# A change to a kernel

A Trainium2 kernel in raw Bass. Each change is traced through the code before it is run; then its result is given, and at the end why.

## The inputs

From the reference program:

~~~python
kernel_name = 'mk_dlrm_tower_d1_rec_r8_7e560a'
~~~

The reference program's inputs, by name, type and shape:

~~~text
dense_ctx: float32 [512, 16]
ids: int32 [512, 32]
tbl_0: float32 [1250, 64]
tbl_1: float32 [12500, 64]
tbl_2: float32 [125000, 64]
tbl_3: float32 [12500, 64]
tbl_4: float32 [1000, 64]
tbl_5: float32 [1250, 64]
tbl_6: float32 [1000, 64]
tbl_7: float32 [1000, 64]
tbl_8: float32 [1250, 64]
tbl_9: float32 [12500, 64]
tbl_10: float32 [12500, 64]
tbl_11: float32 [1250, 64]
tbl_12: float32 [12500, 64]
tbl_13: float32 [125000, 64]
tbl_14: float32 [1000, 64]
tbl_15: float32 [125000, 64]
tbl_16: float32 [1000, 64]
tbl_17: float32 [12500, 64]
tbl_18: float32 [1000, 64]
tbl_19: float32 [12500, 64]
tbl_20: float32 [1000, 64]
tbl_21: float32 [12500, 64]
tbl_22: float32 [1250, 64]
tbl_23: float32 [1250, 64]
tbl_24: float32 [1000, 64]
tbl_25: float32 [1250, 64]
tbl_26: float32 [1000, 64]
tbl_27: float32 [1250, 64]
tbl_28: float32 [1000, 64]
tbl_29: float32 [1250, 64]
tbl_30: float32 [1000, 64]
tbl_31: float32 [1000, 64]
W_top1: float32 [512, 512]
b_top1: float32 [512]
W_top2: float32 [512, 256]
b_top2: float32 [256]
W_top3: float32 [256, 1]
L0_rec_W: float32 [496, 64, 64]
~~~

## The kernel

This version passes the check below.

~~~python
from contextlib import ExitStack
import numpy as np
import concourse.bass as bass
from concourse import mybir
ALU = mybir.AluOpType
ACT = mybir.ActivationFunctionType
AXIS = mybir.AxisListType
F32 = mybir.dt.float32
I32 = mybir.dt.int32
U32 = mybir.dt.uint32
B, F, D = 512, 32, 64
P = 128
H1, H2 = 512, 256
BT = B // P
NP = F // 2
BANK = 512
GU = 4
PARTS = BT
PB = P
HOT_FIELDS = [4, 6, 7, 14, 16, 18, 20, 24]
FIELDS = [f for f in range(F) if f not in HOT_FIELDS] + HOT_FIELDS
HOT_FROM = NP - len(HOT_FIELDS) // 2
HOT_ROWS, HOT_PER = 1024, 8
HOT_P = HOT_ROWS // HOT_PER
LOOKUPS = ([(j, k) for k in range(3) for j in (0, 1)] + [(2, k) for k in range(3)]
           + [(j, k) for k in (3, 4) for j in (0, 1, 2)] + [(3, k) for k in range(5)]
           + [(j, k) for k in (5, 6, 7) for j in range(4)])
def units(n, *ms):
    return [(n, m) for m in ms]
def strided(n, m):
    return [(n + k, m + k) for k in range(0, NP, 4)]
GROUPS = [
    [(n, None) for n in (1, 3, 5, 7)],
    [(n, None) for n in (9, 11, 13, 15)],
    units(14, 0, 1, 2, 3),
    units(15, 0, 1, 2, 3),
    units(4, 0, 1, 2, 3),
    units(5, 0, 1, 2, 3),
    strided(1, 0),
    units(6, 0, 1, 2, 3),
    strided(2, 0),
    units(7, 0, 1, 2, 3),
    units(14, 4, 5, 6, 7),
    units(15, 4, 5, 6, 7),
    units(8, 0, 1, 2, 3),
    units(8, 4, 5, 6, 7),
    units(9, 0, 1, 2, 3),
    units(9, 4, 5, 6, 7),
    units(10, 0, 1, 2, 3),
    strided(2, 1),
    units(10, 4, 5, 6, 7),
    strided(3, 0),
    units(11, 0, 1, 2, 3),
    units(11, 4, 5, 6, 7),
    units(14, 8, 9, 10, 11),
    units(15, 8, 9, 10, 11),
    units(12, 0, 1, 2, 3),
    units(12, 4, 5, 6, 7),
    units(12, 8, 9, 10, 11),
    units(13, 0, 1, 2, 3),
    units(13, 4, 5, 6, 7),
    units(13, 8, 9, 10, 11),
    strided(3, 1),
    strided(3, 2),
]
NG = len(GROUPS)
ORDER = [
    "h12-15 29A t8-11 22C 23A 1C 26C 2A r3 t0-3 27A 24C 3C 16C 14A 12C 20C 13A r4 t4-7 25A 21A 18C 11C 8C r2 15A "
    "5C 10A 30C 28C r2 6C 9A 7A 0C +t8-12 r2 31C 19C +26D r2 +t13-15 17C 4A",
    "22C 1C r2 29A 23A s1.26 10A r2 f0 t4-7 21A z0 28C 11C 15C r3 25A 18C 13C 9A 14A 7A r3 t0-3 3C 5C 0C 20D 31C "
    "r2 17C 4A 12C 8C r1 27A s1.20 6C 2A 30C r6 +t8-15 19C 24C +29A 16C",
    "r2 1C 23A 26D 25A r2 13A 21A f1 z1 22C 15A 18P s2.26 10A a0.0 a0.2 t0-7 2A 24C r1 31C 28D 16D 14A 9A r2 6C "
    "7A 30C 19C s2.28 a0.1 s2.16 a0.3 3C 20A 17C 8C r2 5C 12A 4A 11D +t8-15 r3 0C 27A",
    "26C 1C s2.11 r4 13A 22D 29A 23A f2 25A 21A 11P s3.22 18P z2 b0 t0-7 16D 15P 9A r2 14A 24P 10A 4A a1.3 5P 17C "
    "31C 20P 0C 27A r2 6C 3P 8C 19C 7A r2 30C 12P 2A 28D",
    "c0 r3 s3.16 a1.0 a1.2 a1.1 e3 y3 s3.28 b1 f3 d2 z3 a2.0 a2.1 c1 a2.2 a2.3 b2 c2",
]
def steps():
    out = []
    for part, line in enumerate(ORDER):
        for word in line.split():
            at = part + word.count("+")
            kind, rest = word.lstrip("+")[0], word.lstrip("+")[1:]
            if kind == "h":
                ends = [int(n) for n in rest.split("-")]
                out.append(("hot", at, ends[0], ends[-1] - ends[0] + 1))
            elif kind == "t":
                ends = [int(n) for n in rest.split("-")]
                out.append(("turn", at, ends[0], ends[-1] - ends[0] + 1))
            elif kind == "r":
                out.append(("reduce", int(rest)))
            elif kind == "s":
                out.append(("sum",) + tuple(int(n) for n in rest.split(".")))
            elif kind == "f":
                out.append(("fold", int(rest)))
            elif kind == "z":
                out.append(("z", int(rest)))
            elif kind in "eyd":
                out.append(({"e": "early fold", "y": "early z", "d": "early l1"}[kind], int(rest)))
            elif kind == "a":
                out.append(("l1",) + tuple(int(k) for k in rest.split(".")))
            elif kind in "bc":
                out.append((f"l{2 + (kind == 'c')}", int(rest)))
            else:
                out.append(("main", at, int(word[:-1]), word[-1]))
    return out
STEPS = steps()
WAY = {step[1:3]: step[3] for step in STEPS if step[0] == "main"}
SEQ = [step[:3] if step[0] == "main" else step for step in STEPS
       if step[0] in ("hot", "turn", "main", "l1", "l2", "l3")]
SLOT = {item: i for i, item in enumerate(SEQ)}
LEFT_BUFS = 3
LAST = PARTS - 1
LAST_SPAN = 2
def places():
    place, before = {}, {}
    free = list(range(LEFT_BUFS))
    had = [None] * LEFT_BUFS
    for step in STEPS:
        item = step[:3] if step[0] == "main" else step
        if step[0] == "early l1":
            place[step] = free.pop(0)
            before[step] = had[place[step]]
        elif step[:2] == ("l1", LAST_SPAN):
            place[item], before[item] = place["early l1", LAST_SPAN], None
        elif item in SLOT:
            s = free.pop(0)
            free.append(s)
            place[item], before[item] = s, had[s]
            had[s] = item
    return place, before
SLOT_OF, BEFORE = places()
TURN_OF = {(item[1], item[2] + i): item for item in SEQ if item[0] in ("turn", "hot") for i in range(item[3])}
MAINS = [item[1:] for item in SEQ if item[0] == "main"]
GOES = {way: [at for at in MAINS if WAY[at] == way] for way in "CADP"}
DVE_SUMS = [step[1:] for step in STEPS if step[0] == "sum"]
COLS_TO = [sum(p <= part for p, _ in GOES["C"]) for part in range(PARTS)]
NACT = [sum(p == part for p, _ in GOES["A"]) for part in range(PARTS)]
ACT_GROUPS = sorted({g for _, g in GOES["A"]}, key=lambda g: -sum(h == g for _, h in GOES["A"]))
assert all((part, g) in GOES["A"] for part in range(PARTS) for g in ACT_GROUPS[:NACT[part]])
W_ORDER = [g for part, g in MAINS if part == 0]
GATHERS = [
    [8, 9, 10, 11, 0, 1, 2, 3, 6, 7, 4, 5],
    [8, 9, 10, 11, 12, 13, 14, 15, 4, 5, 6, 7, 3, 0, 1, 2],
    [8, 9, 10, 11, 12, 13, 14, 15, 4, 5, 6, 7, 0, 1, 2, 3],
    [13, 14, 15, 8, 9, 10, 11, 12, 4, 5, 6, 7, 0, 1, 2, 3],
]
ROW_BUFS = 2
AT_ONCE = 8
PACE = 1.0
W_AHEAD = 8
def fetches():
    out = {}
    todo = [(part, n, h) for part in range(PARTS) for n in GATHERS[part] for h in range(2)][2 * AT_ONCE:]
    last = 0
    for k, (part, n, h) in enumerate(todo):
        free = max(MAINS.index((part - ROW_BUFS, g)) for g in range(NG)) if part >= ROW_BUFS else 0
        last = max(last, free, int(PACE * k))
        out.setdefault(MAINS[last], []).append((part, n, h))
    return out
INSIDE = [g for g in range(NG) if any(m is None for _, m in GROUPS[g])]
LATEST = [g for part, g in reversed(MAINS) if part == LAST and g not in ACT_GROUPS + INSIDE][:16 - len(ACT_GROUPS)]
FIRST = ACT_GROUPS + LATEST
SECOND = [g for g in range(NG) if g not in FIRST]
PLACE = {g: (c, q) for c, gs in enumerate([FIRST, SECOND]) for q, g in enumerate(gs)}
NZ = 4
def z_place(g, half, i, o):
    c, q = PLACE[g]
    return 32 * (2 * (i % 2) + half) + 2 * q + o, 2 * c + i // 2
FOLDED = [[k for k in range(NZ) if any(WAY[part, g] != "C" and PLACE[g][0] == k // 2 for g in range(NG))]
          for part in range(PARTS)]
EARLY = STEPS.index(("early fold", LAST))
assert all(step[0] != "main" or step[2] in FIRST for step in STEPS[EARLY:]) and 2 in FOLDED[LAST]
assert all(step[0] != "main" or step[1] < LAST or step[3] != "C" or step[2] in SECOND for step in STEPS[:EARLY])
STARTS = {next(at for at in GOES["C"] if at[0] == part): part for part in range(PARTS)}
LATE_COLS = [step[1:3] for step in STEPS[EARLY:] if step[0] == "main" and step[3] == "C"]
if LATE_COLS:
    STARTS[LATE_COLS[0]] = LAST + 1
COL_BUFS = 11
ACT_BUFS = 4
DVE_BUFS = 2
POOL_BUFS = 2
SPANS = [slice(0, 2 * PB), slice(2 * PB, 3 * PB), slice(3 * PB, 4 * PB)]
def moving_of(unit, half):
    n, m = unit
    if m is None:
        return n - 1 + half
    return n
def moved(n, m):
    return [n - 1, n] if m is None else [n]
def pair_index(i, j):
    return i * F - i * (i + 1) // 2 + (j - i - 1)
def step_of(group):
    units = [n if m is None else m for n, m in group]
    return units[1] - units[0]
def build(nc, a):
    ctx = ExitStack()
    with ctx:
        def sb(name, shape, dt=F32):
            return ctx.enter_context(nc.sbuf_tensor(name, shape, dt))
        def sem(name):
            return ctx.enter_context(nc.semaphore(name))
        ident = sb("ident", [P, P])
        selector = sb("selector", [P, 62])
        ids = sb("ids", [P, BT, F], I32)
        rows = sb("rows", [P, ROW_BUFS, NP, 2, D])
        xt = sb("xt", [P, 2, NP, PB])
        w = sb("w", [P, NG, GU, P])
        prod_col = sb("prod_col", [P, COL_BUFS, 2, GU, PB])
        prod_act = sb("prod_act", [P, ACT_BUFS, 16, D])
        prod_dve = sb("prod_dve", [P, DVE_BUFS, 16, D])
        sums = sb("sums", [P, 2, NZ * P])
        prod_pool = sb("prod_pool", [P, POOL_BUFS, 16, D])
        z = sb("z", [P, NZ, B])
        w1 = sb("w1", [P, NZ, H1])
        w2 = sb("w2", [P, H1 // P, H2])
        w3 = sb("w3", [P, H2 // P])
        b1 = sb("b1", [P, H1 // P])
        b2 = sb("b2", [P, H2 // P])
        h1 = sb("h1", [P, H1 // P, 2 * PB])
        h2 = sb("h2", [P, H2 // P, 2 * PB])
        y = sb("y", [P, B // 4])
        row_no = sb("row_no", [HOT_P, HOT_PER], I32)
        row_cast = sb("row_cast", [HOT_P, HOT_PER])
        hot_ids = sb("hot_ids", [P, len(HOT_FIELDS)], I32)
        hot_cast = sb("hot_cast", [P, len(HOT_FIELDS)])
        hot = prod_col[:HOT_P, :len(HOT_FIELDS)].rearrange("p c h u b -> p (c h u b)").rearrange("p (f k b) -> p f k b", k=HOT_PER, b=PB)
        hot_tables = [t[:HOT_P, i, :].rearrange("p (k d) -> p k d", d=D) for t, n in ((z, 2), (w1, NZ), (h1.rearrange("p (t c) b -> p t (c b)", t=2), 2)) for i in range(n)]
        left = ctx.enter_context(nc.psum_tensor("left", [P, LEFT_BUFS, 2 * BANK], F32))
        zsum = ctx.enter_context(nc.psum_tensor("zsum", [P, BANK], F32))
        spread_more = ctx.enter_context(nc.psum_tensor("spread_more", [P, BANK], F32))
        act_sums = spread_more
        ids_all = prod_act[:HOT_P, 0, :, :].rearrange("p e d -> p (e d)").rearrange("p (f b) -> p f b", b=PB)
        ids_loaded = sem("ids_loaded")
        later_ids_loaded = sem("later_ids_loaded")
        hot_ids_loaded = sem("hot_ids_loaded")
        tables_loaded = [sem(f"tables_loaded{n}") for n in range(HOT_FROM, NP)]
        row_no_ready = sem("row_no_ready")
        hot_casts = sem("hot_casts")
        ids_spread = sem("ids_spread")
        ids_copied = sem("ids_copied")
        hot_made = sem("hot_made")
        rows_loaded = [[sem(f"rows_loaded{s}_{n}") for n in range(NP)] for s in range(ROW_BUFS)]
        w_loaded = [sem(f"w_loaded{c}") for c in range(NG)]
        dense_zero = sem("dense_zero")
        dense_loaded = sem("dense_loaded")
        mlp_loaded = sem("mlp_loaded")
        ident_zero = sem("ident_zero")
        ident_ready = sem("ident_ready")
        selector_zero = sem("selector_zero")
        selector_ready = sem("selector_ready")
        left_done = sem("left_done")
        left_taken = sem("left_taken")
        reduce_done = sem("reduce_done")
        act_added = sem("act_added")
        act_copied = sem("act_copied")
        dve_summed = sem("dve_summed")
        pool_halved = sem("pool_halved")
        pool_summed = sem("pool_summed")
        sums_zero = sem("sums_zero")
        folded = sem("folded")
        z_done = sem("z_done")
        y_stored = sem("y_stored")
        def quarter(span):
            return slice(span.start // 4, span.stop // 4)
        def cols(part):
            return slice(PB * part, PB * part + PB)
        def slot(item):
            return left[:, SLOT_OF[item], :]
        def spread(i):
            return spreads(i // 4)[:, PB * (i % 4):PB * (i % 4) + PB]
        def spreads(half):
            return (zsum, spread_more)[half][:HOT_P, :]
        def zsums(pair):
            return zsum[:, 2 * PB * pair:2 * PB * pair + 2 * PB]
        def block_at(k):
            return BANK * (k // 2) + PB * (k % 2)
        def sums_of(part, g):
            c, q = PLACE[g]
            a = sums[:, part % 2, 2 * P * c:2 * P * c + 2 * P]
            return a.rearrange("p (u h r) -> p h u r", u=GU, h=2)[:, :, :, 2 * q:2 * q + 2]
        def gathers(part, n):
            return sum(p % ROW_BUFS == part % ROW_BUFS for p in range(part + 1)) - (
                n >= HOT_FROM and part % ROW_BUFS == 0)
        def count(order, part):
            return sum(p <= part for p, _ in order)
        def summed(part, g):
            way = WAY[part, g]
            if way == "A":
                return act_added, GOES["A"].index((part, g)) + 1
            if way == "P":
                return pool_summed, GOES["P"].index((part, g)) + 1
            return dve_summed, DVE_SUMS.index((part, g)) + 1
        block = ctx.enter_context(nc.Block())
        @block.sync
        def _(sp):
            sp.dma_start(ids[:, 0, :], a["ids"][:P, :]).then_inc(ids_loaded, 16)
            sp.dma_start(hot_ids[:], a["hot_ids"]).then_inc(hot_ids_loaded, 16)
            for i, f in enumerate(HOT_FIELDS):
                sp.dma_start(hot_tables[i], a[f"tbl_{f}"].rearrange("(p k) d -> p k d", k=HOT_PER)
                             ).then_inc(tables_loaded[i // 2], 16)
            sp.dma_start(ids[:, 1:, :], a["ids"][P:, :].rearrange("(t p) f -> p t f", p=P)).then_inc(later_ids_loaded, 16)
            for k, g in enumerate(W_ORDER):
                if k < W_AHEAD:
                    sp.wait_ge(rows_loaded[0][GATHERS[0][k // 2 + 1]], 32)
                else:
                    sp.wait_ge(left_taken, SLOT["main", 0, W_ORDER[k - W_AHEAD]] + 1)
                sp.dma_start(w[:, g, :, :], a["pair_w"][g]).then_inc(w_loaded[g], 16)
            sp.wait_ge(dense_zero, 1)
            for r, u in a["dense_rows"]:
                k = a["dense_rows"].index((r, u))
                sp.dma_start(z[r:r + 1, 2 + u, :], a["dense_t"][k:k + 1, :]).then_inc(dense_loaded, 16)
            sp.wait_ge(left_taken, max(SLOT[item] for item in SEQ if item[0] == "hot") + 1)
            for dst, name in ((w1, "w_top1"), (w2, "w_top2"), (w3, "w_top3"), (b1, "b_top1"), (b2, "b_top2")):
                sp.dma_start(dst[:], a[name]).then_inc(mlp_loaded, 16)
            for i, span in enumerate(SPANS):
                sp.wait_ge(left_taken, SLOT["l3", i] + 1)
                sp.dma_start(a["out"][span, :].rearrange("(q b) o -> q (b o)", q=4), y[::32, quarter(span)]).then_inc(y_stored, 16)
            sp.wait_ge(y_stored, 16 * len(SPANS))
        @block.gpsimd
        def _(pool):
            pool.memset(ident[:], 0.0).then_inc(ident_zero, 1)
            pool.wait_ge(ident_zero, 1)
            pool.affine_select(out=ident[:], in_=ident[:], compare_op=ALU.not_equal, fill=1.0, base=0,
                               pattern=[[-1, P]], channel_multiplier=1).then_inc(ident_ready, 1)
            pool.iota(row_no[:], pattern=[[1, HOT_PER]], base=0, channel_multiplier=HOT_PER).then_inc(row_no_ready, 1)
            pool.wait_ge(ids_loaded, 16)
            def fetch(part, n, h):
                f = FIELDS[2 * n + h]
                pool.indirect_dma_start(
                    out=rows[:, part % ROW_BUFS, n, h, :], out_offset=None,
                    in_=a[f"tbl_{f}"],
                    in_offset=bass.IndirectOffsetOnAxis(ap=ids[:, part, f:f + 1].bitcast(U32), axis=0),
                ).then_inc(rows_loaded[part % ROW_BUFS][n], 16)
            def add_halves(part, g):
                i = GOES["P"].index((part, g))
                prod = prod_pool[:, i % POOL_BUFS, :, :]
                width = D // 2
                halved = 5 * i
                while width > 1:
                    pool.tensor_tensor(prod[:, :, :width], prod[:, :, :width], prod[:, :, width:2 * width], ALU.add
                                       ).then_inc(pool_halved, 1)
                    halved += 1
                    pool.wait_ge(pool_halved, halved)
                    width //= 2
                if part >= 2:
                    pool.wait_ge(folded, part - 1)
                last = prod.rearrange("p (h u o) d -> p h u o d", h=2, o=2)
                pool.tensor_tensor(sums_of(part, g), last[:, :, :, :, 0], last[:, :, :, :, 1], ALU.add
                                   ).then_inc(pool_summed, 1)
            for n in GATHERS[0][:AT_ONCE]:
                for h in range(2):
                    fetch(0, n, h)
            pool.wait_ge(later_ids_loaded, 16)
            pool.wait_ge(sums_zero, 1)
            after = fetches()
            for part, g in MAINS:
                if WAY[part, g] == "P" or (part, g) in after:
                    pool.wait_ge(left_taken, SLOT["main", part, g] + 1)
                if WAY[part, g] == "P":
                    add_halves(part, g)
                for at in after.get((part, g), []):
                    fetch(*at)
        @block.scalar
        def _(act):
            act.wait_ge(selector_ready, 1)
            act.activation(y[:, :1], selector[:, :1], ACT.Copy)
            for half in range(2):
                act.wait_ge(ids_spread, 4 * half + 4)
                act.activation(ids_all[:, 4 * half:4 * half + 4, :], spreads(half).rearrange("p (f b) -> p f b", b=PB), ACT.Copy
                               ).then_inc(ids_copied, 1)
            act.wait_ge(sums_zero, 1)
            for part in range(PARTS):
                if part >= 2:
                    act.wait_ge(folded, part - 1)
                for j, g in enumerate(g for p, g in GOES["A"] if p == part):
                    act.wait_ge(left_taken, SLOT["main", part, g] + 1)
                    for e in range(16):
                        half, i, o = e // 8, e // 2 % 4, e % 2
                        k = 64 * i + 32 * half + 2 * PLACE[g][1] + o
                        p = prod_act[:, (sum(NACT[:part]) + j) % ACT_BUFS, e, :]
                        op = act.activation(p, p, ACT.Copy, accum_out=act_sums[:, 2 * P * (part % 2) + k:2 * P * (part % 2) + k + 1])
                    op.then_inc(act_added, 1)
                act.wait_ge(act_added, sum(NACT[:part + 1]))
                whole = act_sums[:, 2 * P * (part % 2):2 * P * (part % 2) + 2 * P].rearrange("p (s k) -> p s k", k=32)
                act.activation(sums[:, part % 2, :2 * P].rearrange("p (s k) -> p s k", k=32)[:, :, :2 * NACT[part]],
                               whole[:, :, :2 * NACT[part]], ACT.Copy).then_inc(act_copied, 1)
        @block.vector
        def _(dve):
            dve.memset(selector[:], 0.0).then_inc(selector_zero, 1)
            dve.wait_ge(selector_zero, 1)
            dve.memset(selector[0:D, 30:31], 1.0)
            dve.memset(selector[D:P, 31:32], 1.0).then_inc(selector_ready, 1)
            dve.wait_ge(row_no_ready, 1)
            dve.tensor_copy(row_cast[:], row_no[:]).then_inc(hot_casts, 1)
            dve.wait_ge(hot_ids_loaded, 16)
            dve.tensor_copy(hot_cast[:], hot_ids[:]).then_inc(hot_casts, 1)
            dve.memset(z[:, 2:, :], 0.0).then_inc(dense_zero, 1)
            dve.memset(sums[:], 0.0).then_inc(sums_zero, 1)
            dve.wait_ge(hot_casts, 2)
            dve.wait_ge(ids_copied, 2)
            for k in range(HOT_PER):
                dve.tensor_scalar(hot[:, :, k, :], ids_all, row_cast[:, k:k + 1], None, ALU.is_equal).then_inc(hot_made, 1)
            def take_hot(item):
                _, part, n, count = item
                dve.tensor_copy(xt[:, part, n:n + count, :], slot(item)[:, :PB * count].rearrange("p (n b) -> p n b", b=PB)
                                ).then_inc(left_taken, 1)
            def take_turned(item):
                _, part, n, count = item
                halves = slot(item).rearrange("p (h c) -> p h c", h=2)[:, :, :D * count]
                dve.tensor_copy(xt[:, part % 2, n:n + count, :].rearrange("p n (h b) -> p h n b", h=2),
                                halves.rearrange("p h (n b) -> p h n b", b=D)).then_inc(left_taken, 1)
            def take_row_group(item):
                _, part, g = item
                n, m = GROUPS[g][0]
                way = WAY[part, g]
                ring, bufs, order = {"A": (prod_act, ACT_BUFS, GOES["A"]), "D": (prod_dve, DVE_BUFS, GOES["D"]),
                                     "P": (prod_pool, POOL_BUFS, GOES["P"])}[way]
                i = order.index((part, g))
                if i >= bufs:
                    dve.wait_ge(*summed(*order[i - bufs]))
                out = ring[:, i % bufs, :, :]
                for k in range(m, m + GU):
                    if SLOT[TURN_OF[part, k]] > SLOT[item]:
                        dve.wait_ge(rows_loaded[part % ROW_BUFS][k], 32 * gathers(part, k))
                other = rows[:, part % ROW_BUFS, m:m + GU, :, :].rearrange("p m h d -> p (m h d)")
                dve.tensor_tensor(out.rearrange("p (h j) d -> p h (j d)", h=2),
                                  slot(item).rearrange("p (h j) -> p h j", h=2),
                                  other.unsqueeze(1).to_broadcast([P, 2, BANK]), ALU.mult).then_inc(left_taken, 1)
            def take_col_group(item):
                _, part, g = item
                c = GOES["C"].index((part, g))
                if c >= COL_BUFS:
                    dve.wait_ge(reduce_done, c - COL_BUFS + 1)
                turned = max(SLOT[TURN_OF[part, k]] for n, m in GROUPS[g] for k in moved(n, m))
                others = max([SLOT[TURN_OF[part, m]] for n, m in GROUPS[g] if m is not None], default=turned)
                if others > turned:
                    dve.wait_ge(left_taken, others + 1)
                out = prod_col[:, c % COL_BUFS, :, :, :]
                inp = slot(item).rearrange("p (h u b) -> p h u b", h=2, b=PB)
                n, m = GROUPS[g][0]
                if m is None:
                    other = xt[:, part % 2, n - 1:n - 1 + 2 * GU, :].rearrange("p (u h) b -> p h u b", h=2)
                else:
                    step = step_of(GROUPS[g])
                    other = xt[:, part % 2, m:m + (GU - 1) * step + 1:step, :].unsqueeze(1).to_broadcast([P, 2, GU, PB])
                op = dve.tensor_tensor(out, inp, other, ALU.mult)
                op.then_inc(left_taken, 1)
            def take_l1(item):
                _, i, k = item
                n = SPANS[i].stop - SPANS[i].start
                at = block_at(k) if i == LAST_SPAN else 0
                dve.tensor_scalar(h1[:, k, :n], slot(item)[:, at:at + n], b1[:, k:k + 1], 0.0, ALU.add, ALU.max
                                  ).then_inc(left_taken, 1)
            def take_l2(item):
                _, i = item
                n = SPANS[i].stop - SPANS[i].start
                for k in range(H2 // P):
                    op = dve.tensor_scalar(h2[:, k, :n], slot(item)[:, BANK * k:BANK * k + n], b2[:, k:k + 1], 0.0,
                                           ALU.add, ALU.max)
                op.then_inc(left_taken, 1)
            def take_l3(item):
                _, i = item
                n = SPANS[i].stop - SPANS[i].start
                dve.tensor_copy(y[:, quarter(SPANS[i])], slot(item)[:, :n // 4]).then_inc(left_taken, 1)
            def sum_rows(part, g):
                if DVE_SUMS[0] == (part, g):
                    dve.wait_ge(sums_zero, 1)
                if part >= 2:
                    dve.wait_ge(folded, part - 1)
                dve.wait_ge(left_taken, SLOT["main", part, g] + 1)
                prod = prod_dve[:, GOES["D"].index((part, g)) % DVE_BUFS, :, :]
                dve.tensor_reduce(sums_of(part, g), prod.rearrange("p (h u o) d -> p h u o d", h=2, o=2), AXIS.X, ALU.add
                                  ).then_inc(dve_summed, 1)
            def take_z(part):
                if part == 0:
                    dve.wait_ge(dense_loaded, 16 * NP)
                dve.wait_ge(folded, part + 1 + (part == LAST))
                op = dve.tensor_copy(z[:, :2, cols(part)], zsums(0).rearrange("p (c b) -> p c b", b=PB))
                if part < LAST:
                    op = take_z_inside(part)
                op.then_inc(z_done, 1)
            def take_z_inside(part):
                return dve.tensor_tensor(z[:, 2:, cols(part)], zsums(1).rearrange("p (c b) -> p c b", b=PB),
                                         z[:, 2:, cols(part)], ALU.add)
            for step in STEPS:
                kind = step[0]
                if kind in ("reduce", "fold", "early fold", "early l1"):
                    continue
                if kind == "early z":
                    dve.wait_ge(folded, LAST + 1)
                    take_z_inside(LAST).then_inc(z_done, 1)
                    continue
                if kind == "sum":
                    sum_rows(*step[1:])
                    continue
                if kind == "z":
                    take_z(step[1])
                    continue
                item = step[:3] if kind == "main" else step
                if item == ("l1", 0, 0):
                    dve.wait_ge(mlp_loaded, 80)
                both = item[:2] == ("l1", LAST_SPAN) and item[2] % 2 == 0
                dve.wait_ge(left_done, SLOT[item] + 1 + both)
                if kind == "hot":
                    take_hot(item)
                elif kind == "turn":
                    take_turned(item)
                elif kind == "l1":
                    take_l1(item)
                elif kind == "l2":
                    take_l2(item)
                elif kind == "l3":
                    take_l3(item)
                elif step[3] == "C":
                    take_col_group(item)
                else:
                    take_row_group(item)
        @block.tensor
        def _(pe):
            def spread_ids():
                pe.wait_ge(ident_ready, 1)
                for _ in range(6):
                    pe.matmul(slot(SEQ[0])[:, BANK:BANK + P], ident[:], ident[:], start=True, stop=True)
                pe.wait_ge(hot_casts, 2)
                for i in range(len(HOT_FIELDS)):
                    pe.matmul(spread(i), hot_cast[:, i:i + 1].to_broadcast([P, HOT_P]), ident[:], start=True, stop=True
                              ).then_inc(ids_spread, 1)
            def look_up(item):
                _, part, n, count = item
                made = 0
                for j, k in LOOKUPS:
                    if k == 0:
                        pe.wait_ge(tables_loaded[n + j - HOT_FROM], 32)
                    if k >= made:
                        made = k + 1
                        pe.wait_ge(hot_made, made)
                    for h in range(2):
                        i = 2 * (n + j - HOT_FROM) + h
                        mm = pe.matmul(slot(item)[D * h:D * h + D, PB * j:PB * j + PB], hot_tables[i][:, k, :],
                                       hot[:, i, k, :], start=(j, k) == LOOKUPS[0], stop=(j, k) == LOOKUPS[-1],
                                       tile_position=(0, D * h))
                mm.then_inc(left_done, 1)
            def turn(item):
                _, part, n, count = item
                for i in range(count):
                    pe.wait_ge(rows_loaded[part % ROW_BUFS][n + i], 32 * gathers(part, n + i))
                    for half in range(2):
                        own = slice(D * half, D * half + D)
                        mm = pe.transpose(slot(item)[:, BANK * half + D * i:BANK * half + D * i + D],
                                          rows[own, part % ROW_BUFS, n + i, :, :].rearrange("p h d -> p (h d)"),
                                          ident[own, own])
                mm.then_inc(left_done, 1)
            def row_group(item):
                _, part, g = item
                n = GROUPS[g][0][0]
                for half in range(2):
                    own = slice(D * half, D * half + D)
                    mm = pe.matmul(slot(item)[:, BANK * half:BANK * half + BANK], xt[own, part % 2, n, :],
                                   w[own, g, :, :], start=True, stop=True)
                mm.then_inc(left_done, 1)
            def col_group(item):
                _, part, g = item
                for i, unit in enumerate(GROUPS[g]):
                    for half in range(2):
                        own = slice(D * half, D * half + D)
                        col = BANK * half + PB * i
                        mm = pe.matmul(slot(item)[:, col:col + PB], w[own, g, i, :],
                                       xt[own, part % 2, moving_of(unit, half), :], start=True, stop=True)
                mm.then_inc(left_done, 1)
            def reduce(c):
                part, g = GOES["C"][c]
                pair, q = PLACE[g]
                pe.wait_ge(left_taken, SLOT["main", part, g] + 1)
                first = (part, g) in STARTS
                if STARTS.get((part, g)):
                    pe.wait_ge(z_done, STARTS[part, g])
                for half in range(2):
                    for odd in range(2):
                        s = 2 * odd + half
                        mm = pe.matmul(zsums(pair)[32 * s:32 * s + 32, :],
                                       selector[:, 30 - 2 * q:62 - 2 * q],
                                       prod_col[:, c % COL_BUFS, half, odd::2, :],
                                       start=first, stop=False, tile_position=(0, 32 * s))
                mm.then_inc(reduce_done, 1)
            def fold(part):
                pe.wait_ge(act_copied, part + 1)
                if count(DVE_SUMS, part):
                    pe.wait_ge(dve_summed, count(DVE_SUMS, part))
                if count(GOES["P"], part):
                    pe.wait_ge(pool_summed, count(GOES["P"], part))
                if part == LAST:
                    pe.wait_ge(z_done, LAST + 1)
                fold_chunks(part, [k for k in FOLDED[part] if part < LAST or k < 2], part == LAST and not LATE_COLS)
            def early_fold():
                pe.wait_ge(dve_summed, sum(step[0] == "sum" for step in STEPS[:EARLY]))
                pooled = sum(step[0] == "main" and step[3] == "P" for step in STEPS[:EARLY])
                if pooled:
                    pe.wait_ge(pool_summed, pooled)
                fold_chunks(LAST, [k for k in FOLDED[LAST] if k >= 2], False)
            def fold_chunks(part, chunks, start):
                for k in chunks:
                    mm = pe.matmul(zsums(k // 2)[:, PB * (k % 2):PB * (k % 2) + PB],
                                   sums[:, part % 2, P * k:P * k + P], ident[:],
                                   start=start and k == 0, stop=(k == chunks[-1]))
                mm.then_inc(folded, 1)
            def early_layer1():
                pe.wait_ge(mlp_loaded, 80)
                pe.wait_ge(z_done, LAST + 1)
                for k in range(H1 // P):
                    for c in (2, 3):
                        pe.matmul(slot(("early l1", LAST_SPAN))[:, block_at(k):block_at(k) + PB], w1[:, c, P * k:P * k + P],
                                  z[:, c, SPANS[LAST_SPAN]], start=(k % 2 == 0 and c == 2),
                                  stop=False)
            def layer1(item):
                _, i, k = item
                n = SPANS[i].stop - SPANS[i].start
                if i == LAST_SPAN:
                    pe.wait_ge(z_done, PARTS + 1)
                    for c in (0, 1):
                        mm = pe.matmul(slot(item)[:, block_at(k):block_at(k) + PB], w1[:, c, P * k:P * k + P], z[:, c, SPANS[i]],
                                       start=False, stop=(k % 2 == 1 and c == 1))
                else:
                    pe.wait_ge(mlp_loaded, 80)
                    pe.wait_ge(z_done, SPANS[i].stop // PB)
                    for c in range(NZ):
                        mm = pe.matmul(slot(item)[:, :n], w1[:, c, P * k:P * k + P], z[:, c, SPANS[i]],
                                       start=(c == 0), stop=(c == NZ - 1))
                mm.then_inc(left_done, 1)
            def layer2(item):
                _, i = item
                n = SPANS[i].stop - SPANS[i].start
                for k in range(H1 // P):
                    pe.wait_ge(left_taken, SLOT["l1", i, k] + 1)
                    for o in range(H2 // P):
                        mm = pe.matmul(slot(item)[:, BANK * o:BANK * o + n], w2[:, k, P * o:P * o + P], h1[:, k, :n],
                                       start=(k == 0), stop=(k == H1 // P - 1))
                mm.then_inc(left_done, 1)
            def layer3(item):
                _, i = item
                n = SPANS[i].stop - SPANS[i].start
                pe.wait_ge(left_taken, SLOT["l2", i] + 1)
                for k in range(H2 // P):
                    for q in range(4):
                        mm = pe.matmul(slot(item)[32 * q:32 * q + 32, :n // 4], w3[:, k:k + 1].to_broadcast([P, 32]),
                                       h2[:, k, n // 4 * q:n // 4 * q + n // 4],
                                       start=(k == 0), stop=(k == H2 // P - 1), tile_position=(0, 32 * q))
                mm.then_inc(left_done, 1)
            spread_ids()
            reduced = 0
            for step in STEPS:
                kind = step[0]
                if kind in ("sum", "z", "early z"):
                    continue
                if kind == "early fold":
                    early_fold()
                    continue
                if kind == "reduce":
                    for _ in range(step[1]):
                        reduce(reduced)
                        reduced += 1
                    continue
                if kind == "fold":
                    fold(step[1])
                    continue
                item = step[:3] if kind == "main" else step
                if BEFORE[item]:
                    pe.wait_ge(left_taken, SLOT[BEFORE[item]] + 1)
                if kind == "early l1":
                    early_layer1()
                    continue
                if kind == "hot":
                    look_up(item)
                elif kind == "turn":
                    turn(item)
                elif kind == "l1":
                    layer1(item)
                elif kind == "l2":
                    layer2(item)
                elif kind == "l3":
                    layer3(item)
                else:
                    _, part, g, way = step
                    pe.wait_ge(left_taken, max(SLOT[TURN_OF[part, k]] for n, m in GROUPS[g] for k in moved(n, m)) + 1)
                    if part == 0:
                        pe.wait_ge(w_loaded[g], 16)
                    if (part, g) == GOES["C"][0]:
                        pe.wait_ge(selector_ready, 1)
                    if way == "C":
                        col_group(item)
                    else:
                        row_group(item)
def kernel(**inputs):
    import concourse.bacc as bacc
    from concourse.bass_utils import run_bass_kernel_spmd
    w = np.asarray(inputs["L0_rec_W"])
    none = np.zeros((D, D), w.dtype)
    w_top1 = np.asarray(inputs["W_top1"])
    pair_w = np.zeros((NG, P, GU, P), w.dtype)
    row_of = np.zeros((P, NZ), np.int64)
    dense_at = {}
    for g, group in enumerate(GROUPS):
        for i, (n, m) in enumerate(group):
            for half in range(2):
                if m is None:
                    k = n - 1 + half
                    own, others = FIELDS[2 * k + half], [None, None]
                    others[1 - half] = FIELDS[2 * k + 1 - half]
                    place = [len(w) + k] * 2
                else:
                    own, others = FIELDS[2 * n + half], FIELDS[2 * m:2 * m + 2]
                    place = [None, None]
                both = [none, none]
                for o, other in enumerate(others):
                    if other is not None:
                        place[o] = pair_index(min(own, other), max(own, other))
                        both[o] = w[place[o]] if own < other else w[place[o]].T
                pair_w[g, D * half:D * half + D, i] = np.concatenate(both, axis=1)
                for o in range(2):
                    r, c = z_place(g, half, i, o)
                    row_of[r, c] = place[o]
                    if place[o] >= len(w):
                        dense_at[place[o] - len(w)] = (r, c - 2)
    arrays = {f"tbl_{f}": np.asarray(inputs[f"tbl_{f}"]) for f in range(F)}
    for f in HOT_FIELDS:
        tbl = np.zeros((HOT_ROWS, D), arrays[f"tbl_{f}"].dtype)
        tbl[:len(arrays[f"tbl_{f}"])] = arrays[f"tbl_{f}"]
        arrays[f"tbl_{f}"] = tbl
    arrays["ids"] = np.asarray(inputs["ids"])
    arrays["hot_ids"] = arrays["ids"][:PB, HOT_FIELDS]
    arrays["pair_w"] = pair_w
    arrays["dense_t"] = np.asarray(inputs["dense_ctx"]).T
    arrays["w_top1"] = w_top1[row_of]
    arrays["w_top2"] = np.asarray(inputs["W_top2"]).reshape(H1 // P, P, H2).transpose(1, 0, 2)
    arrays["w_top3"] = np.asarray(inputs["W_top3"]).reshape(H2 // P, P).T
    arrays["b_top1"] = np.asarray(inputs["b_top1"]).reshape(H1 // P, P).T
    arrays["b_top2"] = np.asarray(inputs["b_top2"]).reshape(H2 // P, P).T
    arrays = {k: np.ascontiguousarray(v) for k, v in arrays.items()}
    nc = bacc.Bacc("TRN2", target_bir_lowering=False, num_devices=1)
    aps = {k: nc.dram_tensor(f"{k}_dram", v.shape, mybir.dt.from_np(v.dtype), kind="ExternalInput").ap()
           for k, v in arrays.items()}
    aps["out"] = nc.dram_tensor("out_dram", (B, 1), F32, kind="ExternalOutput").ap()
    aps["dense_rows"] = [dense_at[k] for k in range(NP)]
    build(nc, aps)
    arrays = {f"{k}_dram": v for k, v in arrays.items()}
    return run_bass_kernel_spmd(nc, [arrays], core_ids=[0]).results[0]["out_dram"]
~~~

## The check

Each version is built for the chip and then run in the instruction-level simulator with its race detector on. The run must end, and the outputs must be finite and agree with the reference within bounds. A version can fail by a data race, a semaphore race, a deadlock, NaN or inf, wrong values, a read of memory that it has not written, or a refusal by the build. The simulator fills memory that was never written with NaN and refuses most reads of bytes that still belong to an earlier tile.

## Change 1, to the kernel above

~~~diff
--- before.py
+++ after.py
@@ -130,6 +130,8 @@
             had[s] = item
     return place, before
 SLOT_OF, BEFORE = places()
+ACT_L1 = [("l1", LAST_SPAN, k) for k in (1, 3)]
+TAKEN = {item: i for i, item in enumerate(item for item in SEQ if item not in ACT_L1)}
 TURN_OF = {(item[1], item[2] + i): item for item in SEQ if item[0] in ("turn", "hot") for i in range(item[3])}
 MAINS = [item[1:] for item in SEQ if item[0] == "main"]
 GOES = {way: [at for at in MAINS if WAY[at] == way] for way in "CADP"}
@@ -254,6 +256,8 @@
         reduce_done = sem("reduce_done")
         act_added = sem("act_added")
         act_copied = sem("act_copied")
+        act_l1 = sem("act_l1")
+        act_l2 = sem("act_l2")
         dve_summed = sem("dve_summed")
         pool_halved = sem("pool_halved")
         pool_summed = sem("pool_summed")
@@ -304,17 +308,17 @@
                 if k < W_AHEAD:
                     sp.wait_ge(rows_loaded[0][GATHERS[0][k // 2 + 1]], 32)
                 else:
-                    sp.wait_ge(left_taken, SLOT["main", 0, W_ORDER[k - W_AHEAD]] + 1)
+                    sp.wait_ge(left_taken, TAKEN["main", 0, W_ORDER[k - W_AHEAD]] + 1)
                 sp.dma_start(w[:, g, :, :], a["pair_w"][g]).then_inc(w_loaded[g], 16)
             sp.wait_ge(dense_zero, 1)
             for r, u in a["dense_rows"]:
                 k = a["dense_rows"].index((r, u))
                 sp.dma_start(z[r:r + 1, 2 + u, :], a["dense_t"][k:k + 1, :]).then_inc(dense_loaded, 16)
-            sp.wait_ge(left_taken, max(SLOT[item] for item in SEQ if item[0] == "hot") + 1)
+            sp.wait_ge(left_taken, max(TAKEN[item] for item in SEQ if item[0] == "hot") + 1)
             for dst, name in ((w1, "w_top1"), (w2, "w_top2"), (w3, "w_top3"), (b1, "b_top1"), (b2, "b_top2")):
                 sp.dma_start(dst[:], a[name]).then_inc(mlp_loaded, 16)
             for i, span in enumerate(SPANS):
-                sp.wait_ge(left_taken, SLOT["l3", i] + 1)
+                sp.wait_ge(left_taken, TAKEN["l3", i] + 1)
                 sp.dma_start(a["out"][span, :].rearrange("(q b) o -> q (b o)", q=4), y[::32, quarter(span)]).then_inc(y_stored, 16)
             sp.wait_ge(y_stored, 16 * len(SPANS))
         @block.gpsimd
@@ -356,7 +360,7 @@
             after = fetches()
             for part, g in MAINS:
                 if WAY[part, g] == "P" or (part, g) in after:
-                    pool.wait_ge(left_taken, SLOT["main", part, g] + 1)
+                    pool.wait_ge(left_taken, TAKEN["main", part, g] + 1)
                 if WAY[part, g] == "P":
                     add_halves(part, g)
                 for at in after.get((part, g), []):
@@ -374,7 +378,7 @@
                 if part >= 2:
                     act.wait_ge(folded, part - 1)
                 for j, g in enumerate(g for p, g in GOES["A"] if p == part):
-                    act.wait_ge(left_taken, SLOT["main", part, g] + 1)
+                    act.wait_ge(left_taken, TAKEN["main", part, g] + 1)
                     for e in range(16):
                         half, i, o = e // 8, e // 2 % 4, e % 2
                         k = 64 * i + 32 * half + 2 * PLACE[g][1] + o
@@ -385,6 +389,15 @@
                 whole = act_sums[:, 2 * P * (part % 2):2 * P * (part % 2) + 2 * P].rearrange("p (s k) -> p s k", k=32)
                 act.activation(sums[:, part % 2, :2 * P].rearrange("p (s k) -> p s k", k=32)[:, :, :2 * NACT[part]],
                                whole[:, :, :2 * NACT[part]], ACT.Copy).then_inc(act_copied, 1)
+            n = SPANS[LAST_SPAN].stop - SPANS[LAST_SPAN].start
+            for item in ACT_L1:
+                k = item[2]
+                act.wait_ge(left_done, SLOT[item] + 1)
+                act.activation(h1[:, k, :n], slot(item)[:, block_at(k):block_at(k) + n], ACT.Relu, bias=b1[:, k:k + 1]
+                               ).then_inc(act_l1, 1)
+            act.wait_ge(left_done, SLOT["l2", LAST_SPAN] + 1)
+            act.activation(h2[:, 1, :n], slot(("l2", LAST_SPAN))[:, BANK:BANK + n], ACT.Relu, bias=b2[:, 1:2]
+                           ).then_inc(act_l2, 1)
         @block.vector
         def _(dve):
             dve.memset(selector[:], 0.0).then_inc(selector_zero, 1)
@@ -432,8 +445,8 @@
                 c = GOES["C"].index((part, g))
                 if c >= COL_BUFS:
                     dve.wait_ge(reduce_done, c - COL_BUFS + 1)
-                turned = max(SLOT[TURN_OF[part, k]] for n, m in GROUPS[g] for k in moved(n, m))
-                others = max([SLOT[TURN_OF[part, m]] for n, m in GROUPS[g] if m is not None], default=turned)
+                turned = max(TAKEN[TURN_OF[part, k]] for n, m in GROUPS[g] for k in moved(n, m))
+                others = max([TAKEN[TURN_OF[part, m]] for n, m in GROUPS[g] if m is not None], default=turned)
                 if others > turned:
                     dve.wait_ge(left_taken, others + 1)
                 out = prod_col[:, c % COL_BUFS, :, :, :]
@@ -455,7 +468,7 @@
             def take_l2(item):
                 _, i = item
                 n = SPANS[i].stop - SPANS[i].start
-                for k in range(H2 // P):
+                for k in range(H2 // P if i != LAST_SPAN else 1):
                     op = dve.tensor_scalar(h2[:, k, :n], slot(item)[:, BANK * k:BANK * k + n], b2[:, k:k + 1], 0.0,
                                            ALU.add, ALU.max)
                 op.then_inc(left_taken, 1)
@@ -468,7 +481,7 @@
                     dve.wait_ge(sums_zero, 1)
                 if part >= 2:
                     dve.wait_ge(folded, part - 1)
-                dve.wait_ge(left_taken, SLOT["main", part, g] + 1)
+                dve.wait_ge(left_taken, TAKEN["main", part, g] + 1)
                 prod = prod_dve[:, GOES["D"].index((part, g)) % DVE_BUFS, :, :]
                 dve.tensor_reduce(sums_of(part, g), prod.rearrange("p (h u o) d -> p h u o d", h=2, o=2), AXIS.X, ALU.add
                                   ).then_inc(dve_summed, 1)
@@ -498,6 +511,8 @@
                     take_z(step[1])
                     continue
                 item = step[:3] if kind == "main" else step
+                if item in ACT_L1:
+                    continue
                 if item == ("l1", 0, 0):
                     dve.wait_ge(mlp_loaded, 80)
                 both = item[:2] == ("l1", LAST_SPAN) and item[2] % 2 == 0
@@ -571,7 +586,7 @@
             def reduce(c):
                 part, g = GOES["C"][c]
                 pair, q = PLACE[g]
-                pe.wait_ge(left_taken, SLOT["main", part, g] + 1)
+                pe.wait_ge(left_taken, TAKEN["main", part, g] + 1)
                 first = (part, g) in STARTS
                 if STARTS.get((part, g)):
                     pe.wait_ge(z_done, STARTS[part, g])
@@ -631,7 +646,10 @@
                 _, i = item
                 n = SPANS[i].stop - SPANS[i].start
                 for k in range(H1 // P):
-                    pe.wait_ge(left_taken, SLOT["l1", i, k] + 1)
+                    if ("l1", i, k) in ACT_L1:
+                        pe.wait_ge(act_l1, ACT_L1.index(("l1", i, k)) + 1)
+                    else:
+                        pe.wait_ge(left_taken, TAKEN["l1", i, k] + 1)
                     for o in range(H2 // P):
                         mm = pe.matmul(slot(item)[:, BANK * o:BANK * o + n], w2[:, k, P * o:P * o + P], h1[:, k, :n],
                                        start=(k == 0), stop=(k == H1 // P - 1))
@@ -639,8 +657,10 @@
             def layer3(item):
                 _, i = item
                 n = SPANS[i].stop - SPANS[i].start
-                pe.wait_ge(left_taken, SLOT["l2", i] + 1)
+                pe.wait_ge(left_taken, TAKEN["l2", i] + 1)
                 for k in range(H2 // P):
+                    if i == LAST_SPAN and k == 1:
+                        pe.wait_ge(act_l2, 1)
                     for q in range(4):
                         mm = pe.matmul(slot(item)[32 * q:32 * q + 32, :n // 4], w3[:, k:k + 1].to_broadcast([P, 32]),
                                        h2[:, k, n // 4 * q:n // 4 * q + n // 4],
@@ -665,7 +685,7 @@
                     continue
                 item = step[:3] if kind == "main" else step
                 if BEFORE[item]:
-                    pe.wait_ge(left_taken, SLOT[BEFORE[item]] + 1)
+                    pe.wait_ge(left_taken, TAKEN[BEFORE[item]] + 1)
                 if kind == "early l1":
                     early_layer1()
                     continue
@@ -681,7 +701,7 @@
                     layer3(item)
                 else:
                     _, part, g, way = step
-                    pe.wait_ge(left_taken, max(SLOT[TURN_OF[part, k]] for n, m in GROUPS[g] for k in moved(n, m)) + 1)
+                    pe.wait_ge(left_taken, max(TAKEN[TURN_OF[part, k]] for n, m in GROUPS[g] for k in moved(n, m)) + 1)
                     if part == 0:
                         pe.wait_ge(w_loaded[g], 16)
                     if (part, g) == GOES["C"][0]:
~~~

### Trace

1. The hunks in order:
- `ACT_L1` names `("l1", 2, 1)` and `("l1", 2, 3)`; `TAKEN` numbers SEQ without them.
- New semaphores `act_l1` and `act_l2`.
- SP: its four `left_taken` thresholds (weights, MLP loads, output stores) use `TAKEN`.
- Pool and ACT: their `left_taken` waits use `TAKEN`.
- ACT tail: two Relu activations from PSUM `left` into `h1[:, 1]` and `h1[:, 3]`, then one into `h2[:, 1]`.
- DVE: `turned` and `others` use `TAKEN`; `take_l2` does only k=0 for span 2; `sum_rows` uses `TAKEN`; the main loop skips `ACT_L1`.
- PE: `reduce`, the slot reuse wait and the turn wait use `TAKEN`; `layer2` waits on `act_l1` for k=1 and 3; `layer3` waits on `act_l2` before k=1 of span 2.

2. Do the new thresholds match the increments? `left_taken` is incremented only by DVE, once per taken item in SEQ order. The two skipped items sit in the last line: `a2.0 a2.1 c1 a2.2 a2.3 b2 c2`. Let t be the `TAKEN` index of a2.0. Then c1 is t+1, a2.2 is t+2, b2 is t+3 and c2 is t+4. DVE increments for exactly these, so the counts reach t+1 to t+5. For every item before a2.1, `TAKEN` equals `SLOT`. The final store waits for t+5, which c2's `take_l3` supplies. The thresholds are consistent.

3. Can any `TAKEN[...]` lookup meet a missing key? `BEFORE` is None for the l1 items of the last span. Before d2 the free list is the slots of l1(1,2), l1(1,1) and l2(1). The early l1 pops the first with before = l1(1,2). l3(1) follows l1(1,1), l2(2) follows l2(1), and l3(2) follows l3(1). None is in `ACT_L1`. `had` never records a last-span l1 item either. In `layer2`, k=1 and 3 go to `act_l1`; k=0 and 2 use `TAKEN`. No lookup fails.

4. `left_done` remains numbered by `SLOT`, and PE still increments it once per SEQ item, including both ACT items. The ACT waits `SLOT[item] + 1` therefore mean that item's last matmul and all earlier ones. The Trainium skill's TensorE page states that MATMULs complete in program order, so this is sound for completion.

5. Does ACT read `b1` or `b2` before the load? It has no `mlp_loaded` wait. PE waits `mlp_loaded` for 80 in `early_layer1` before the matmuls that increment `left_done`; all five loads total 80, so the full value covers b1 and b2. This closes transitively. Each bias is a [128,1] fp32 SBUF operand, legal for `activation`; the sources are fp32 PSUM and the destinations SBUF.

6. Can ACT overwrite `h1[:, 1, :128]` while `layer2(1)` reads it? b1 stands before a2.0 in the last line. `left_done` at `SLOT["l1",2,1]+1` follows its matmuls. DVE's older write to the same row came before `layer2(1)`, which waited for it. For `h2[:, 1]`, `layer3(1)` is c1, before b2, and ACT waits for b2. Both the WAR and the WAW close.

7. Are the consumers ordered? `layer2(2)` meets k=1 at `act_l1 >= 1` and k=3 at `act_l1 >= 2`; ACT increments in queue order. `layer3(2)` waits for `left_taken` t+4 (h2 row 0) and then `act_l2 >= 1` before k=1. Each semaphore has one incrementing engine, so no wait can be met by a different producer.

8. Is there a cycle? ACT reaches its tail after the part 3 `act_copied`, which `fold(3)` needs and which does not depend on the tail. PE issues a2.0, a2.1, c1, a2.2, a2.3 without waiting on `act_l1`; only b2 waits. DVE goes from a2.0 to c1 to a2.2 with waits met by PE. No cycle appears.

9. The PSUM banks come next. Each `left` slot is 1024 fp32, two banks. `block_at(k)` gives k=0 to 0, k=1 to 128, k=2 to 512, k=3 to 640. All four blocks lie in one slot, taken by "early l1". So k=0 and k=1 share the slot's first bank on all 128 partitions, and k=2 and k=3 share its second.

10. What holds DVE and ACT apart in the first bank? DVE for a2.0 has `both` = 1 and waits `left_done >= SLOT[a2.0] + 2`. ACT for a2.1 waits `left_done >= SLOT[a2.1] + 1`. As a2.1 follows a2.0 directly, the two values are equal. One increment releases both: DVE reads columns 0:128 and ACT columns 128:256 of one bank, in all four quadrants. Neither waits on `left_taken` or `act_l1` of the other. In the passing code one engine took both blocks in queue order, and `both` kept PE's writes out; that separation does not cover a second reader.

11. The second bank repeats it. DVE for a2.2 waits `SLOT[a2.2] + 2`, ACT for a2.3 waits `SLOT[a2.3] + 1`, again the same number. DVE reads 512:640 and ACT 640:768 with no edge between them.

12. Do disjoint columns or pure reads excuse this? The Trainium skill's PSUM page says that ScalarE reading with VectorE reading one bank and quadrant collides, even at disjoint columns, and returns wrong data. The bytes themselves do not overlap, so only a bank-aware check would report it. The printed lines do not show whether the detector counts two reads.

13. Is layer 2 similar? l2(2) puts o=0 at column 0 and o=1 at 512. DVE reads the first bank, ACT the second. Different banks, so this closes. PE's early k=0 matmuls of `layer3(2)` write l3(1)'s slot, which is neither of these banks. PE writing a2.2 while DVE and ACT read a2.0 and a2.1 is also in a different bank.

14. The semaphore counts, keys, operand legality and buffer hazards close. What remains is the unordered DVE/ACT read pair in one bank, twice, each released by the same `left_done` value. It is met before any output is stored. The forecast is a PSUM bank conflict reported as a data race; the residual doubt is whether read against read counts in the check.

Verdict before the run: it fails with a data race (chance of passing: 40 in 100).

### Result

The version failed with a data race.

~~~text
PsumBankConflict: PSUM bank conflict (core 0): Activation READ(left) and the earlier DVE READ(left) both use PSUM bank 2, partitions 0-31, and nothing orders them: the earlier instruction is DVE instruction #186 and engine Activation is only synchronized with DVE instructions through #185.
Prior Instruction I-2211 : DVE TensorScalarPtr wait:S[left_done]>=153 out=[dt.float32@h1_set:[[1024, 128], [1, 128]]] in=[dt.float32@left_set+1024:[[3072, 128], [1, 128]], dt.float32@b1_set:[[4, 128], [1, 1]], 0] op0=AluOpType.add reverse0=False op1=AluOpType.max reverse1=False apply_transpose=False is_tensor_scalar_addr=False is_scalar_tensor_tensor=False is_tensor_tensor_scan=False negate_second_output=False  update:S[left_taken]++1
Current Instruction I-1635 : ACT Activation wait:S[left_done]>=153 out=[dt.float32@h1_set+256:[[1024, 128], [1, 128]]] in=[dt.float32@left_set+1152:[[3072, 128], [1, 128]], dt.float32@b1_set+1:[[4, 128], [1, 1]], 1, 0] func=ActivationFunctionType.Relu  update:S[act_l1]++1
~~~

## Trying a fix

Step 10 found it: DVE reads `left`+1024 and Activation `left`+1152, bank 2, both on `left_done` >= 153; step 11 is the twin. `ACT_L1`'s (1, 3) splits both banks. A repair gives each engine a whole bank, with ACT waiting for the last matmul into its own.

~~~diff
--- before.py
+++ after.py
@@ -131,5 +131,5 @@
     return place, before
 SLOT_OF, BEFORE = places()
-ACT_L1 = [("l1", LAST_SPAN, k) for k in (1, 3)]
+ACT_L1 = [("l1", LAST_SPAN, k) for k in (2, 3)]
 TAKEN = {item: i for i, item in enumerate(item for item in SEQ if item not in ACT_L1)}
 TURN_OF = {(item[1], item[2] + i): item for item in SEQ if item[0] in ("turn", "hot") for i in range(item[3])}
@@ -393,5 +393,5 @@
             for item in ACT_L1:
                 k = item[2]
-                act.wait_ge(left_done, SLOT[item] + 1)
+                act.wait_ge(left_done, SLOT[ACT_L1[-1]] + 1)
                 act.activation(h1[:, k, :n], slot(item)[:, block_at(k):block_at(k) + n], ACT.Relu, bias=b1[:, k:k + 1]
                                ).then_inc(act_l1, 1)
~~~

DVE now reads only the bank of k=0 and 1, ACT only that of k=2 and 3, and the wait for a2.3 keeps PE's writes out of ACT's bank. `TAKEN` becomes a2.0, a2.1, c1, b2, c2, still five increments, and `layer2` finds k=2 and 3 at `act_l1` 1 and 2. No wait forms a cycle. Layer 2 already uses separate banks. The small risk is a hidden fault in the ACT tail, such as its biases or `h2` row. Chance of passing: 92 in 100.

The patched version passed the check.

The run confirms that giving each engine a whole bank cures the conflict, with two layer 1 blocks still on ACT, now k=2 and k=3, and k=1 back on DVE; the patched version was not run on a chip. In change 1 the k=2 block, then on DVE, already waited for PE's k=3 matmuls through `both`; what moves later is ACT's first layer 1 read, from after a2.1 to after a2.3. The two edits were tested only together. The second pair went with the new split, and no other printed place needs mending.

## Why change 1 failed

The message and the Trainium skill's PSUM page decide it: ScalarE and VectorE reads that overlap on one bank and quadrant, disjoint columns included, are measured as a hardware error with wrong data. Before the change DVE read both blocks itself, in queue order, and `both` kept PE's writes out. A chip would be exposed whenever the two reads overlap in time; not run.

The trace in hindsight. The forecast was right, by the real cause: step 10 decided it by finding equal `left_done` thresholds in one bank, and step 12 supplied the rule.

Step 1, "its four `left_taken` thresholds", is false: the diff changes three SP wait lines. Step 14, "It is met before any output is stored", is false: c0 precedes a2.0 in the last line, and its `left_taken` increment already releases the span 0 store.

The result settles the doubt in steps 12 and 14: the checker counts read against read. Step 13's claim that layer 2 uses separate banks fits the patched version, which keeps the split and passed.

To carry over. When part of a PSUM evacuation moves from VectorE to ScalarE, map each block to its bank and quadrant, and check that a wait, or a chain of waits, orders the two engines wherever they share both, even for reads of disjoint columns.
